# A change to a kernel

A Trainium2 kernel in Tile. Each change is traced through the code before it is run; then its result is given, and at the end why.

## The inputs

From the reference program:

~~~python
kernel_name = 'mk_seq_preln_d2_jaxref_r8_b7c2e4'
~~~

The reference program's inputs, by name, type and shape:

~~~text
L0_attn_x: float32 [8, 1024, 128]
L0_attn_Wq: float32 [256, 128]
L0_attn_Wkv_down: float32 [64, 128]
L0_attn_Wk_up: float32 [256, 64]
L0_attn_Wv_up: float32 [256, 64]
L0_attn_Wo: float32 [128, 256]
L0_ffn_gate_w: float32 [14, 128]
L0_ffn_w1: float32 [14, 128, 256]
L0_ffn_b1: float32 [14, 256]
L0_ffn_w2: float32 [14, 256, 128]
L0_ffn_b2: float32 [14, 128]
L1_attn_Wq: float32 [128, 128]
L1_attn_Wk: float32 [128, 128]
L1_attn_Wv: float32 [128, 128]
L1_attn_Wo: float32 [128, 128]
L1_ffn_router_w: float32 [8, 128]
L1_ffn_W1: float32 [8, 128, 512]
L1_ffn_b1: float32 [8, 512]
L1_ffn_W2: float32 [8, 512, 128]
L1_ffn_b2: float32 [8, 128]
~~~

## The kernel

This version passes the check below. Parts that the changes do not touch are left out, as marked.

~~~python
from contextlib import ExitStack
from types import SimpleNamespace
import concourse.bass as bass
import concourse.tile as tile
from concourse import mybir
from concourse._compat import with_exitstack
F32 = mybir.dt.float32
BF16 = mybir.dt.bfloat16
U32 = mybir.dt.uint32
AF = mybir.ActivationFunctionType
ALU = mybir.AluOpType
AX = mybir.AxisListType
# ... lines 13 to 16 left out
D = 128
# ... lines 18 to 67 left out
):
# ... lines 69 to 132 left out
    def looked_up(table, nt, engine, top):
        held = {}
        def value(j):
            if j not in held:
                n = min(6, nt - j)
                _, values = nc.values_load_multi_w_load_instructions(
                    table[0:1, j:j + n], engines=[engine], min_val=0, max_val=top,
# ... lines 140 to 142 left out
            return held.pop(j)
# ... lines 144 to 157 left out
    with ExitStack() as ph:
        wts = ph.enter_context(tc.tile_pool(name="a_w", bufs=1))
# ... lines 160 to 165 left out
            engines={mybir.EngineType.PE, mybir.EngineType.DVE, mybir.EngineType.Activation}
        ))
        def pinned(f, *args, **kw):
            return tc.keep_in_program_order(f(*args, **kw))
        wkd_sb = wts.tile([R0, D], F32, name="wkd_sb")
        nc.scalar.dma_start(out=wkd_sb, in_=wkd)
        wku_sb = wts.tile([R0, 2 * P], F32, name="wku_sb")
        nc.scalar.dma_start(out=wku_sb, in_=wku)
        wq_sb = wts.tile([P, 2 * P], F32, name="wq_sb")
        nc.scalar.dma_start(out=wq_sb, in_=wq)
        wvu_sb = wts.tile([R0, 8 * HD0], F32, name="wvu_sb")
        nc.scalar.dma_start(out=wvu_sb, in_=wvu)
        wo0_sb = wts.tile([P, 2, D], F32, name="wo0_sb")
        nc.scalar.dma_start(out=wo0_sb, in_=wo0.rearrange("(g p) d -> p g d", p=P))
        gate_sb = wts.tile([P, E0], F32, name="gate_sb")
        nc.scalar.dma_start(out=gate_sb, in_=gate)
        ones_h = wts.tile([P, P], BF16, name="ones_h")
        nc.gpsimd.memset(ones_h, 1.0)
        wk_sb, wv_sb = (wts.tile([D, 8 * HD0], F32, name=name) for name in ("wk_sb", "wv_sb"))
        def load_rest():
            for b in range(1, NB):
                pinned(nc.sync.dma_start, out=xs[b], in_=x[b].rearrange("(c p) d -> p c d", p=P))
            pinned(nc.sync.dma_start, out=blob, in_=blob0)
            nil = work.tile([P, TI0 * D], F32, name="nil", tag="nums", bufs=1)
            pinned(nc.gpsimd.memset, nil, 0.0)
            pinned(
                nc.gpsimd.dma_start,
                out=rows_in[:E0 * REG0, :].rearrange("(e r) d -> e r d", e=E0)[:, :TW0, :].rearrange(
                    "e (p i) d -> p e (i d)", i=TI0
                ),
                in_=nil.unsqueeze(1).to_broadcast([P, E0, TI0 * D]),
            )
            pinned(
                nc.gpsimd.dma_start,
                out=rows_in[E0 * REG0:, :].rearrange("(p i) d -> p (i d)", i=TI0), in_=nil,
            )
        vs, outs = {}, {}
        qTs, kTs, nmps, nbs = {}, {}, {}, {}
        def bank(shape=(P, BLK), name="big"):
            return big.tile(list(shape), F32, name=name, tag="big")
        class Norm:
            def __init__(self, b, c0, n, xn, xt):
                self.b, self.c0, self.n, self.xn, self.xt = b, c0, n, xn, xt
                self.off = stat0.tile([P, n], F32, name=f"off{n}", bufs=3)
                self.st = stat0.tile([P, n, 6], F32, name=f"bnst{n}", bufs=2)
            def stats(self, i, n=2):
                for j in range(i, i + n):
                    nc.vector.bn_stats(self.st[:, j, :], xs[self.b][:, self.c0 + j, :])
                for j in range(i, i + n):
                    nc.vector.bn_aggr(mvs[self.b][:, self.c0 + j, :], self.st[:, j, :])
            def power(self):
                cs = slice(self.c0, self.c0 + self.n)
                ve = stat0.tile([P, self.n], F32, name=f"ve{self.n}")
                nc.vector.tensor_scalar(ve, mvs[self.b][:, cs, 1], LN_EPS, None, ALU.add)
                pinned(nc.gpsimd.tensor_tensor, rstds[self.b][:, cs], ve, mhalf[:, :self.n], ALU.pow)
            def offset(self):
                cs = slice(self.c0, self.c0 + self.n)
                nc.vector.scalar_tensor_tensor(
                    self.off, mvs[self.b][:, cs, 0], -1.0, rstds[self.b][:, cs], ALU.mult, ALU.mult
                )
            def scaled(self, i, shared=False):
                for j in (i, i + 1):
                    c = self.c0 + j
                    if shared and j % 2:
                        nc.vector.tensor_scalar(
                            self.xn[:, c, :], xs[self.b][:, c, :], mvs[self.b][:, c, 0:1],
                            rstds[self.b][:, c:c + 1], ALU.subtract, ALU.mult,
                        )
                        continue
                    nc.scalar.activation(
                        self.xn[:, c, :], xs[self.b][:, c, :], AF.Identity, bias=self.off[:, j:j + 1],
                        scale=rstds[self.b][:, c:c + 1],
                    )
            def turned(self, i, n=CPK):
                tp = bank((P, n, P), "tp")
                for j in range(n):
                    nc.tensor.transpose(tp[:, j, :], self.xn[:, self.c0 + i + j, :], ident)
                c = self.c0 + i
                nc.scalar.copy(self.xt[:, c * P:(c + n) * P], tp.rearrange("p c t -> p (c t)"))
        def combined_weights():
# ... lines 246 to 253 stand in the diff
                vs[b] = work.tile([P, CPB, 8 * HD0], F32, name="v")
            for i in range(2):
                c = 2 * c2 + i
                nc.tensor.matmul(
                    ps[:, i, :], lhsT=xT[b][:, c * P:(c + 1) * P], rhs=wv_sb, start=True, stop=True
                )
            nc.scalar.copy(vs[b][:, 2 * c2:2 * c2 + 2, :], ps)
        def project(n, of_k, h):
            b, g = divmod(n, 2)
            if n not in kTs:
                qTs[n] = work.tile([P, T], F32, name="qT", bufs=3)
                kTs[n] = work.tile([P, T], F32, name="kT", bufs=3)
            dst, w = (kTs, wk_sb) if of_k else (qTs, wq_sb)
            cols = slice(h * BLK, (h + 1) * BLK)
            ps = bank(name="prj")
            nc.tensor.matmul(ps, lhsT=w[:, g * P:(g + 1) * P], rhs=xT[b][:, cols], start=True, stop=True)
            nc.scalar.copy(dst[n][:, cols], ps)
        def largest(n, qc, kb, hp, pools=(big, big)):
            if n not in nmps:
                nmps[n] = stat0.tile([P, 4, CPB, 2], F32, name="nmp")
                nbs[n] = work.tile([P, T], BF16, name="nb")
            for h, pool in zip((2 * hp, 2 * hp + 1), pools):
                r = slice(32 * h, 32 * h + 32)
                ps = pool.tile([P, BLK], F32, name="big" if pool is big else "st")
                nc.tensor.matmul(
                    ps, lhsT=qTs[n][r, qc * P:(qc + 1) * P], rhs=kTs[n][r, kb * BLK:(kb + 1) * BLK],
                    start=True, stop=True,
                )
                nc.vector.tensor_reduce(nmps[n][:, h, qc, kb:kb + 1], ps, AX.X, ALU.max, negate=True)
        spreading = []
        def spread(n, qb):
            nm = stat0.tile([P, 4, CPK], F32, name="nm")
            spreading.append((n, qb, nm))
            nc.vector.tensor_reduce(nm, nmps[n][:, :, qb * CPK:(qb + 1) * CPK, :], AX.X, ALU.min)
        def spread_rows():
            n, qb, nm = spreading.pop(0)
            ps = bank(name="nmt")
            nc.tensor.transpose(ps[:4 * CPK, :P], nm.rearrange("p h c -> p (h c)"), ident)
            parts = [stat0.tile([4 * CPK, P], BF16, name=f"part{i}") for i in range(3)]
            rest = stat0.tile([4 * CPK, P], F32, name="rest_m")
            nc.vector.tensor_copy(parts[0], ps[:4 * CPK, :P])
            nc.vector.tensor_tensor(rest, ps[:4 * CPK, :P], parts[0], ALU.subtract)
            nc.vector.tensor_copy(parts[1], rest)
            nc.vector.tensor_tensor(parts[2], rest, parts[1], ALU.subtract)
# ... lines 298 to 304 stand in the diff
        def scores(n, qb, kc, heads, e):
            cols = slice(qb * BLK, (qb + 1) * BLK)
            for h, pool in heads:
                r = slice(32 * h, 32 * h + 32)
                r3 = slice(32 * h, 32 * h + 3)
                st = pool.tile([P, BLK], F32, name="st" if pool is sc else "big")
                nc.tensor.matmul(st, lhsT=ones_h[r3, :], rhs=nbs[n][r3, cols], start=True, stop=False)
                nc.tensor.matmul(
                    st, lhsT=kTs[n][r, kc * P:(kc + 1) * P], rhs=qTs[n][r, cols], start=False, stop=True
                )
                nc.scalar.activation(e[:, h, :], st, AF.Exp, scale=SCALE0)
        vds, tops = {}, []
        def weigh(n, qb, kc, e, den, half=None):
            b, g = divmod(n, 2)
            key = (n, qb, den)
            if kc == (1 if den else 0):
                vds[key] = pvd.tile([P, BLK], F32, name="den" if den else "num")
            cols = slice(0, BLK) if half is None else slice(half * BLK // 2, (half + 1) * BLK // 2)
            for h in range(4):
                c0 = (4 * g + h) * HD0
                nc.tensor.matmul(
                    vds[key][32 * h:32 * h + 32, cols],
                    lhsT=ones[:, :HD0] if den else vs[b][:, kc, c0:c0 + HD0], rhs=e[:, h, cols],
                    start=kc == (1 if den else 0), stop=kc == CPB - 1 and half != 0,
                )
        def settle(n, qb, pieces):
            b, g = divmod(n, 2)
            if (b, 0) not in outs:
                outs[b, 0] = work.tile([P, 2, T], F32, name="outT", bufs=1)
            out_b, top = outs[b, 0], tops.pop(0)
            s = work.tile([P, BLK], F32, name="dens", bufs=1)
            nc.scalar.copy(s, vds.pop((n, qb, True)))
            w = BLK // pieces
            def divide(i):
                cols = slice(i * w, (i + 1) * w)
                nc.vector.reciprocal(s[:, cols], s[:, cols])
                pinned(
                    nc.gpsimd.tensor_tensor,
                    out_b[:, g, qb * BLK + i * w:qb * BLK + (i + 1) * w], top[:, cols], s[:, cols], ALU.mult,
                )
            return [lambda i=i: divide(i) for i in range(pieces)]
        def numerator(n, qb):
            s = work.tile([P, BLK], F32, name="nums", bufs=1)
            nc.scalar.copy(s, vds.pop((n, qb, False)))
            tops.append(s)
        moving = []
        restart = wts.tile([P, E0, CPB + 1], F32, name="restart")
        nc.gpsimd.memset(restart, 1.0)
        nc.gpsimd.memset(restart[:, :, 0], 0.0)
        class Finish:
            def __init__(self, b, c0, n):
                self.b, self.c0, self.n = b, c0, n
                self.shape = [P, n, E0]
                self.flat = "p c e -> p (c e)"
            def project(self, i, n=CPK):
                b, c0 = self.b, self.c0 + i
                ps = bank((P, n, D), "op")
                for j in range(n):
                    c = c0 + j
                    for g in range(2):
                        nc.tensor.matmul(
                            ps[:, j, :], lhsT=outs[b, 0][:, g, c * P:(c + 1) * P], rhs=wo0_sb[:, g, :],
                            start=g == 0, stop=g == 1,
                        )
                xv = xs[b][:, c0:c0 + n, :]
                nc.vector.tensor_tensor(xv, ps, xv, ALU.add)
            def norm(self):
                b = self.b
                if (b, 1) not in outs:
                    outs[b, 1] = work.tile([P, CPB, D], F32, name="xn2", bufs=2)
                    xT[b] = work.tile([P, T], F32, name="xT")
                self.xn = outs[b, 1]
                return Norm(b, self.c0, self.n, self.xn, xT[b])
            def tile(self, name, shape=None, **kw):
                return stat0.tile([P, CPB, *(shape or self.shape)[2:]], F32, name=name, **kw)[:, :self.n]
            def logits(self):
                lg = bank(self.shape, "lg")
                for j in range(self.n):
                    c = self.c0 + j
                    nc.tensor.matmul(
# ... lines 385 to 413 left out
            def third(self):
                cand = self.tile("cand")
                nc.vector.tensor_tensor(
                    cand, self.rest, self.top2.unsqueeze(2).to_broadcast(self.shape), ALU.is_lt
                )
                nc.vector.tensor_tensor(cand, cand, self.indices(), ALU.max)
                self.cand = cand
            def fourth(self):
                self.oh2 = self.choose(1, self.cand)
            def exponential2(self):
                self.e2 = self.tile("e2", [P, self.n])
                nc.scalar.activation(self.e2, self.top2, AF.Exp)
            def softmax(self):
                self.p1, self.p2 = (self.tile(name, [P, self.n]) for name in ("p1", "p2"))
                nc.vector.tensor_reduce(self.p1, self.ex, AX.X, ALU.add)
                nc.vector.reciprocal(self.p1, self.p1)
                nc.vector.tensor_tensor(self.p2, self.e2, self.p1, ALU.mult)
            def weights(self):
                s = self.tile("s12", [P, self.n])
                nc.vector.tensor_tensor(s, self.p1, self.p2, ALU.add)
                nc.vector.tensor_scalar(s, s, 1e-10, None, ALU.max)
                nc.vector.reciprocal(s, s)
                for k, p in enumerate((self.p1, self.p2)):
                    nc.vector.tensor_tensor(shares[:, k, self.b, self.c0:self.c0 + self.n], p, s, ALU.mult)
            def count(self):
                n = self.n
                both, ahead = (
                    stat0.tile([P, E0, CPB + 1], F32, name=name, bufs=1) for name in ("both", "ahead")
                )
                if n < CPB:
                    nc.vector.memset(both, 0.0)
                nc.vector.tensor_copy(both[:, :, 0], counts)
                nc.vector.tensor_tensor(
                    both[:, :, 1:n + 1].rearrange("p e c -> p c e"), self.oh1, self.oh2, ALU.add
                )
                flat = "p e c -> p (e c)"
                nc.vector.tensor_tensor_scan(
                    ahead.rearrange(flat), restart.rearrange(flat), both.rearrange(flat), 0.0, ALU.mult, ALU.add
                )
                nc.vector.tensor_copy(counts, ahead[:, :, CPB])
                self.both, self.ahead = both[:, :, 1:n + 1], ahead[:, :, :n]
            def rank(self):
                ps = bank([P, E0, self.n], "rk")
                nc.tensor.matmul(
                    ps.rearrange("p e c -> p (e c)"), lhsT=below, rhs=self.both, start=True, stop=False
                )
                nc.tensor.matmul(
                    ps.rearrange("p e c -> p (e c)"), lhsT=ones, rhs=self.ahead, start=False, stop=True
                )
                self.picks = []
                for oh in (self.oh1, self.oh2):
                    pick = self.tile("cand")
                    nc.vector.tensor_tensor(pick, ps.rearrange("p e c -> p c e"), oh, ALU.mult)
                    self.picks.append(pick)
            def places(self):
                n, b, c0 = self.n, self.b, self.c0
                ats = [stat0.tile([P, CPB], U32, name=f"at{k}") for k in range(2)]
                for k in range(2):
                    mine = ranks[:, k, b, c0:c0 + n]
                    nc.vector.tensor_reduce(mine, self.picks[k], AX.X, ALU.add)
                    to = self.tile("to", [P, n])
                    nc.vector.scalar_tensor_tensor(
                        to, chosen[:, k, b, c0:c0 + n], float(UNIT * REG0), mine, ALU.mult, ALU.add
                    )
                    nc.vector.tensor_scalar(ats[k][:, :n], to, float(TW0), None, ALU.add)
                xn = self.xn
                def move(j, k):
                    ins = nc.gpsimd.indirect_dma_start(
                        out=rows_in, out_offset=bass.IndirectOffsetOnAxis(ap=ats[k][:, j:j + 1], axis=0),
                        in_=xn[:, c0 + j, :], in_offset=None,
                    )
                    tc.declare_no_dep(ins.ins, group="rows_in", reason="rows are distinct")
                    tc.add_to_no_dep_group("rows_in", ins.ins)
                    tc.keep_in_program_order(ins)
                moving.extend(lambda j=j, k=k: move(j, k) for k in range(2) for j in range(n))
            def choice(self):
                return [
                    self.logits, self.first, self.exponentials, self.second, self.third, self.fourth,
                    self.exponential2, self.count, self.rank, self.places, self.softmax, self.weights,
                ]
# ... lines 494 to 499 stand in the diff
            n, qb = blocks[j // HALVES]
            i = j % HALVES
            largest(n, qb * CPK + i // 4, (i // 2) % 2, 1 - i % 2, **kw)
# ... lines 503 to 509 stand in the diff
        for f in norms:
            f.offset()
# ... lines 512 to 524 stand in the diff
            elif j == HALVES + 1:
                spread_rows()
            if j >= 4 and j % 2 == 0 and beside:
                beside.pop(0)()
        todo = {h: [] for h in range(STEPS)}
        for h, piece in enumerate(beside):
            todo[h].append(piece)
        def at(h, f, *args):
            todo[h].append(lambda: f(*args))
        def normalised(h0, norm, stats, power, offset, scaled, turned):
            for i, h in enumerate(stats):
                at(h0 + h, lambda i=i: norm[0].stats(2 * i))
            at(h0 + power, lambda: norm[0].power())
            at(h0 + offset, lambda: norm[0].offset())
            for i, h in enumerate(scaled):
                at(h0 + h, lambda i=i: norm[0].scaled(2 * i))
            for i, h in enumerate(turned):
                at(h0 + h, lambda i=i: norm[0].turned(CPK * i))
        def start_norm(b, norms):
            xn = work.tile([P, CPB, D], F32, name="xn", bufs=1)
            xT[b] = work.tile([P, T], F32, name="xT")
            norms.append(Norm(b, 0, CPB, xn, xT[b]))
        def prepare(b):
            h0, norm = 64 * (b - 1), []
            at(h0, start_norm, b, norm)
            normalised(h0, norm, (0, 2, 4, 6), 6, 10, (11, 12, 13, 14), (13, 16))
            for (of_k, i), h in zip(((True, 0), (False, 0), (True, 1), (False, 1)), (20, 21, 24, 25)):
                at(h0 + h, project, 2 * b, of_k, i)
            for i, h in enumerate((32, 33, 36, 37)):
                at(h0 + h, values, b, i)
            h1 = h0 + (64 if b < NB - 1 else 48)
            for (of_k, i), h in zip(((True, 0), (False, 0), (True, 1), (False, 1)), (0, 1, 4, 5)):
                at(h1 + h, project, 2 * b + 1, of_k, i)
        def complete(b):
            h0, f, norm = 64 * (b + 1), Finish(b, 0, CPB), []
            at(h0 + 8, f.project, 0)
            at(h0 + 17, f.project, CPK)
            at(h0 + 10, lambda: norm.append(f.norm()))
            normalised(h0, norm, (12, 14, 20, 22), 22, 26, (27, 28, 29, 30), (29, 32))
            hs = (36, 38, 37, 42, 46, 50, 47, 54, 56, 58, 62, 66)
            if b == NB - 2:
                hs = (33, 34, 34, 38, 39, 40, 40, 41, 42, 43, 44, 45)
            for h, piece in zip(hs, f.choice()):
                at(h0 + h, piece)
        def last_half():
            h0, f, norm = 64 * (NB - 1), Finish(NB - 1, 0, CPK), []
            at(h0 + 46, f.project, 0)
            at(h0 + 46, lambda: norm.append(f.norm()))
            normalised(h0, norm, (47, 47), 47, 48, (48, 49), (50,))
            for h, piece in zip((51, 52, 53, 53, 54, 55, 55, 56, 57, 58, 59, 60), f.choice()):
                at(h0 + h, piece)
        for b in range(NB):
            if b:
                complete(b - 1)
            if b + 1 < NB:
# ... lines 580 to 585 stand in the diff
                for hp in range(2):
                    quiet = h + LEAD >= STEPS
                    if hp == 0:
                        e = work.tile([P, 4, BLK], F32, name="e", bufs=4)
# ... lines 590 to 595 stand in the diff
                        if weighing is not None:
                            weigh(*weighing, den=False, half=hp)
                            if hp == 1 and weighing[2] == CPB - 1:
                                numerator(*weighing[:2])
                    elif hp == 0:
                        weigh(*weighing, den=False)
                    elif summing is not None:
                        weigh(*summing, den=True)
                        if summing[2] == CPB - 1:
                            dividing = settle(*summing[:2], pieces=8)
                            dividing.pop(0)()
                    for _ in range(2 if quiet else h % 2):
                        if dividing:
                            dividing.pop(0)()
                    if kc % 2 == 1 and hp == 1:
                        for i in range(4):
                            if not quiet:
                                pinned(nc.gpsimd.tensor_tensor, first[:, i, :], first[:, i, :], e[:, i, :], ALU.add)
                            elif h < STEPS - 1:
                                nc.vector.tensor_tensor(first[:, i, :], first[:, i, :], e[:, i, :], ALU.add)
                    if hp == 1:
                        weighing = (n, qb, kc, e)
                        if kc % 2 == 0:
                            first = e
                        else:
                            summing = (n, qb, kc, first)
                    if moving and (quiet or h % 4 == 2):
                        moving.pop(0)()
                    if not quiet and h % HALVES == (HALVES - 1 - LEAD) % HALVES:
                        spread(*blocks[(h + LEAD) // HALVES])
                    if spreading and h % HALVES == (HALVES + 1 - LEAD) % HALVES:
                        spread_rows()
                    for piece in todo.pop(h):
                        piece()
                    h += 1
        n, qb = blocks[-1]
        weigh(n, qb, CPB - 2, first, den=True)
        weigh(*weighing, den=True)
        weigh(*weighing, den=False)
        f = Finish(NB - 1, CPK, CPK)
        norm = f.norm()
        s = work.tile([P, BLK], F32, name="dens", bufs=1)
        num, den = (vds.pop((n, qb, d)) for d in (False, True))
        for i in range(CPK + 1):
            if i < CPK:
                cols = slice(i * P, (i + 1) * P)
                nc.vector.reciprocal(s[:, cols], den[:, cols])
                nc.vector.tensor_tensor(
                    outs[NB - 1, 0][:, n % 2, qb * BLK + i * P:qb * BLK + (i + 1) * P], num[:, cols], s[:, cols],
                    ALU.mult,
                )
            if i:
                f.project(i - 1, 1)
                norm.stats(i - 1, 1)
        norm.power()
        norm.offset()
        for i in range(0, CPK, 2):
            norm.scaled(i, shared=True)
        norm.turned(0)
        for piece in f.choice():
            piece()
        for piece in moving:
            piece()
    wts1 = ctx.enter_context(tc.tile_pool(name="c_w", bufs=1, side="right"))
    wq1_sb = wts1.tile([P, D], F32, name="wq1_sb")
    wkv_sb = wts1.tile([P, 2 * D], F32, name="wkv1_sb")
    wo_sb = wts1.tile([P, 2, D], F32, name="wo1_sb")
    router_sb = wts1.tile([P, E1], F32, name="router_sb")
    low = wts1.tile([SUB, 2, SUB], BF16, name="low")
    later = wts1.tile([SUB, SUB], BF16, name="later")
    no_state = wts1.tile([P, H1 * VW], F32, name="no_state")
    restart1 = wts1.tile([P, E1, CPB + 1], F32, name="restart1")
    vas = [wts1.tile([P, PAIR * H1, 2, 16], F32, name=f"va{i}") for i in range(4)]
    nil1 = wts1.tile([P, TI0, RW1], F32, name="nil1")
    counts1 = keep.tile([P, E1], F32, name="counts1")
    rows1 = dram.tile([ROWS1, RW1], F32, name="rows1")
    def load_layer1():
        nc.sync.dma_start(out=wq1_sb, in_=wq1)
        nc.sync.dma_start(out=wkv_sb, in_=wkv1)
        nc.sync.dma_start(out=wo_sb, in_=wo1)
# ... lines 676 to 702 left out
    with ExitStack() as ph:
# ... lines 704 to 723 left out
        def turn(t):
# ... lines 725 to 728 left out
            nc.scalar.copy(xt, ps.rearrange("p i t -> p (i t)"))
# ... lines 730 to 740 left out
            ps = py_ps.tile([P, TI0, D], F32, name="py")
# ... lines 742 to 769 left out
                    to = work.tile([P, half], F32, name="to", bufs=1)
# ... lines 771 to 779 left out
        ):
# ... lines 781 to 783 left out
            t = ahead.pop(0)
            ready = [(t, turn(t))]
            for j in range(NT0):
# ... lines 787 to 790 left out
                if ahead:
                    t = ahead.pop(0)
                    ready.append((t, turn(t)))
                (t, xt), w = ready.pop(0), weights.pop(0)
                made.append((j, t, w, hidden0(w, xt)))
                if len(made) > 1:
                    output0(*made.pop(0))
# ... lines 798 to 806 left out
            output0(*made.pop(0))
# ... lines 808 to 813 left out
    with ExitStack() as ph:
# ... lines 815 to 853 left out
        def normalise(dst, p):
            off, rs = norms.pop(p)
# ... lines 856 to 867 left out
        def behind_within(ins):
            if products:
                behind(ins, products.pop(), mybir.DependencyClass.Sync)
# ... lines 871 to 902 left out
        def transposed(dst, src):
# ... lines 904 to 906 left out
            nc.scalar.copy(dst, tp.rearrange("p c t -> p (c t)"))
# ... lines 908 to 910 left out
        def front_transposed(p):
            xTs[p] = xt = work.tile([P, TP], F32, name="xTp", bufs=3)
            transposed(xt, xns.pop(p))
        def front_project(p):
            qks[p] = qk = work.tile([P, 2, TP], F32, name="qk", bufs=4)
            ps = pm.tile([P, 2, TP], F32, name="qk_ps", tag="pm")
            for i, w in enumerate((wq1_sb, wkv_sb[:, :D])):
# ... lines 918 to 922 left out
        def keys_values(p):
            ps = pm.tile([P, 2, PAIR, D], F32, name="kv_ps", tag="pm")
            xt = xTs.pop(p)
# ... lines 926 to 932 left out
            for s in range(2):
                r = slice(SUB * s, SUB * s + SUB)
                nc.scalar.copy(
                    vas[p % 4][r, :, s, :HD1], ps[r, 0].rearrange("p c (h m) -> p (c h) m", h=H1)
                )
            nc.scalar.copy(kk, ps[:, 1])
# ... lines 939 to 983 left out
        def within(p):
            oT = pm.tile([P, PAIR, 2, 2, SUB], F32, name="oT", tag="pm")
            am = ams.pop(p)
# ... lines 987 to 997 left out
            nc.scalar.copy(oTs[p], oT.rearrange("p c r l t -> p c r (l t)"))
        def turned(p):
            os_[p] = o = pm.tile([P, PAIR, 2, 4, 2, VW], F32, name="o", tag="pm")
            oT = oTs.pop(p)
            for i in range(PAIR):
                for _, s in halves():
                    cols = slice(i * P + SUB * s, i * P + SUB * s + SUB)
                    state = states.pop((p, i, s)).rearrange("p (l r g m) -> p l r g m", l=2, r=2, g=4)
# ... lines 1006 to 1015 left out
        def divide(p):
            o = os_.pop(p)
# ... lines 1018 to 1030 left out
        def att_transposed(p):
# ... lines 1032 to 1036 left out
            nc.scalar.copy(atts[p], tp.rearrange("p c (l t) -> p c l t", l=2))
        def project_out(p):
            attT = atts.pop(p)
            py = pm.tile([P, PAIR, D], F32, name="py", tag="pm")
# ... lines 1041 to 1130 left out
        def move(row, at, c):
# ... lines 1132 to 1138 left out
            last = next(
                i for i in reversed(nc.cur_bb.bb.instructions) if i.engine == ins.engine and i.name not in moves
# ... lines 1141 to 1150 left out
        def scatter(n):
            for _ in range(n):
                if moving:
                    moving.pop(0)()
# ... lines 1155 to 1173 left out
        def pieces(t, slot):
            for f in slots.pop((t, slot), ()):
# ... lines 1176 to 1275 left out
    with ExitStack() as ph:
# ... lines 1277 to 1279 left out
        def tiles1(main, first, last):
# ... lines 1281 to 1324 left out
                ps = py_ps.tile([P, TI0, D], F32, name="py")
# ... lines 1326 to 1331 left out
                at = work.tile([P, TI0], U32, name="to", bufs=4)
# ... lines 1333 to 1347 left out
            ):
                made, ahead = [], [fetch1(j) for j in range(first, min(first + 4, last))]
                t = ahead.pop(0)
                ready = [(t, stage1(first), turn1(t))]
                for j in range(first, last):
                    if j + 4 < last:
                        ahead.append(fetch1(j + 4))
                    if ahead:
                        t = ahead.pop(0)
                        ready.append((t, stage1(j + 1), turn1(t)))
                    t, w, xt = ready.pop(0)
                    made.append((t, w, hidden1(w, xt)))
                    if len(made) > 1:
                        output1(*made.pop(0))
                output1(*made.pop(0))
# ... lines 1363 to 1390 left out
        ps = psum.tile([P, E1], F32, name="pc", tag="pc")
        nc.tensor.matmul(ps, lhsT=ones, rhs=n, start=True, stop=True)
# ... lines 1393 to 1408 left out
    before = psum.tile(full, F32, name="pc", tag="pc")
    nc.tensor.matmul(before.rearrange(flat), lhsT=v.below, rhs=at.rearrange(flat), start=True, stop=True)
# ... lines 1411 to 1426 left out
    to = res.tile([P, NCHUNK], F32, name="to_d")
# ... lines 1428 to 1449 left out
        py = psum.tile([P, CPK, D], F32, name="py")
# ... lines 1451 to 1543 left out
~~~

## The check

Each version is built for the chip and then run in the instruction-level simulator with its race detector on. The run must end, and the outputs must be finite and agree with the reference within bounds. A version can fail by a data race, a semaphore race, a deadlock, NaN or inf, wrong values, a read of memory that it has not written, or a refusal by the build. The simulator fills memory that was never written with NaN and refuses most reads of bytes that still belong to an earlier tile. Tile gives a tile its slot at its first write; tiles of one tag take their slots in the order in which the code first writes them, while other ready work may be reordered; a deadlock over slots is found when the kernel is built.

## Change 1, to the kernel above

~~~diff
--- before.py
+++ after.py
@@ -246,8 +246,7 @@
             ps = bank((P, 2, 8 * HD0), "lat")
             for i, w in enumerate((wku_sb, wvu_sb)):
                 nc.tensor.matmul(ps[:, i, :], lhsT=wkd_sb, rhs=w, start=True, stop=True)
-            nc.scalar.copy(wk_sb, ps[:, 0, :])
-            nc.scalar.copy(wv_sb, ps[:, 1, :])
+            return [lambda w=w, i=i: nc.scalar.copy(w, ps[:, i, :]) for i, w in enumerate((wk_sb, wv_sb))]
         def values(b, c2):
             ps = bank((P, 2, 8 * HD0), "val")
             if c2 == 0:
@@ -298,7 +297,8 @@
             for i in range(3):
                 for h in range(4):
                     row = 32 * h + i
-                    nc.sync.dma_start(
+                    engine = (nc.scalar, nc.sync, nc.gpsimd)[i] if (n, qb) == blocks[0] else nc.sync
+                    engine.dma_start(
                         out=nbs[n][row:row + 1, qb * BLK:(qb + 1) * BLK].rearrange("o (c t) -> o c t", c=CPK),
                         in_=parts[i][CPK * h:CPK * (h + 1), :],
                     )
@@ -494,6 +494,7 @@
         blocks = [(n, qb) for n in range(2 * NB - 2) for qb in range(2)]
         blocks += [(2 * NB - 2, 0), (2 * NB - 1, 0), (2 * NB - 2, 1), (2 * NB - 1, 1)]
         LEAD = 24
+        START = 19
         HALVES = 16
         STEPS = len(blocks) * HALVES
         def smax_step(j, **kw):
@@ -503,7 +504,7 @@
         xn = work.tile([P, CPB, D], F32, name="xn", bufs=1)
         xT[0] = work.tile([P, T], F32, name="xT")
         norms = [Norm(0, c0, CPK, xn, xT[0]) for c0 in (0, CPK)]
-        combined_weights()
+        weights_ready = combined_weights()
         for f in norms:
             f.stats(0, CPK)
             f.power()
@@ -512,13 +513,14 @@
             for i in range(0, CPK, 2):
                 f.scaled(i, shared=True)
             f.turned(0)
+            weights_ready.pop(0)()
         for of_k, h in ((False, 0), (True, 0), (True, 1)):
             project(0, of_k, h)
         load_rest()
         beside = [lambda: project(0, False, 1)]
         beside += [lambda c2=c2: values(0, c2) for c2 in range(CPB // 2)]
         beside += [lambda of_k=of_k, h=h: project(1, of_k, h) for h in range(2) for of_k in (True, False)]
-        for j in range(LEAD):
+        for j in range(START):
             smax_step(j, pools=(big, sc))
             if j == HALVES - 1:
                 spread(*blocks[0])
@@ -580,6 +582,7 @@
                 prepare(b + 1)
         last_half()
         weighing, summing, dividing = None, None, []
+        late_steps = list(range(START, LEAD))
         h = 0
         for n, qb in blocks:
             for kc in range(CPB):
@@ -590,6 +593,8 @@
                     if not quiet:
                         scores(n, qb, kc, ((2 * hp, sc), (2 * hp + 1, sc)), e)
                         smax_step(h + LEAD)
+                        if late_steps and h % 2:
+                            smax_step(late_steps.pop(0))
                     elif hp == 0:
                         scores(n, qb, kc, ((0, sc), (2, big), (1, sc), (3, big)), e)
                     if kc % 2 == 0:
~~~

### Trace

1. The diff, in order.
 - Hunk 1: `combined_weights` returns two lambdas that copy `ps[:, i, :]` (one "big" PSUM bank, name "lat") into `wk_sb` and `wv_sb`. Before, the copies were made inside it.
 - Hunk 2: in `spread_rows`, the twelve row DMAs into `nbs[n]` for `blocks[0]` go to scalar, sync and gpsimd by `i`. All other blocks stay on sync.
 - Hunk 3: `START = 19` is added beside `LEAD = 24`.
 - Hunk 4: `weights_ready` holds the returned list.
 - Hunk 5: one pop of `weights_ready` after each norm's `turned(0)`. The opening loop becomes `range(START)`.
 - Hunk 6: `late_steps = list(range(START, LEAD))`, so 19 to 23.
 - Hunk 7: in the main loop, after `smax_step(h + LEAD)`, odd `h` also runs one late step. This touches `nmps`, the "big" tag, `qTs` and `kTs`.

2. Hunk 1, closures. `lambda w=w, i=i: nc.scalar.copy(w, ps[:, i, :])` binds `w` and `i` by default arguments, and `ps` is local to the one call. The first pop fills `wk_sb`, the second `wv_sb`. There are two norms, `for c0 in (0, CPK)`, so two pops. The first reader of `wk_sb` is `project(0, True, 0)`, after both pops. `wv_sb` is first read by `values(0, 0)` in `beside`, later still. ScalarE may read PSUM and write SBUF in F32. The names are written before they are read.

3. Does the longer life of "lat" starve the "big" tag? The order of first writes is lat, tp of norm 0, tp of norm 1, then the project banks. The last read of lat is the second copy, which comes after the copy out of the second tp. With one slot the first tp would already wait on lat, whose release needs a copy written later. With two slots the second tp takes the bank of the first, which the first `nc.scalar.copy(self.xt...)` releases. The `bufs` of `big` is in lines left out. Two row-maximum banks and others rotate through it in the passing version, and nothing printed shows a single slot, so no deadlock can be shown here.

4. Hunk 2, legality. `parts[i]` and `nbs[n]` are both BF16, so no DMA casts. Source and destination are SBUF, neither is PSUM, and no transpose is asked for, so gpsimd is allowed. The twelve destination rows `32 * h + i` are distinct. The readers are the matmuls `rhs=nbs[n][r3, cols]`, ordered by Tile's semaphores whichever queue issues. The Trainium skill's page on DMA states that DMAs on different queues are not ordered among themselves; here no two touch the same bytes. The condition `(n, qb) == blocks[0]` uses the pair popped from `spreading`, which is (0, 0) at the call for j = 17. This closes.

5. Hunk 5, the opening loop. With 19 trips, j runs 0 to 18. j = 15 (`HALVES - 1`) spreads `blocks[0]` after steps 0 to 15 have filled its chunks. j = 17 (`HALVES + 1`) calls `spread_rows`. Both still happen.
 The `beside` pops fall at j = 4, 6, ..., 18: eight. With HALVES = 16 and two `hp` per `kc`, CPB is 8, so `beside` has 1 + 4 + 4 = 9 entries. One is left: the last, `project(1, False, 1)`. Is it lost? `for h, piece in enumerate(beside): todo[h].append(piece)` puts it into `todo[0]`, run at h = 0. It writes columns 512 to 1023 of `qTs[1]`, first needed for block (1, 1), whose steps start at j = 48, h = 24. So it arrives in time.

6. Hunk 7, which late step runs when. `h` starts at 0 and rises by one per `hp`, so odd `h` means `hp == 1`. Trips:
 - h = 0: `smax_step(24)`, no late step.
 - h = 1: 25, then late 19.
 - h = 3: 27, then late 20.
 - h = 5: 29, then late 21.
 - h = 7: 31, then late 22.
 - h = 9: 33, then late 23.
 After h = 9 the list is empty. All are far from `quiet`, so every late step runs.

7. When is the result of these steps consumed? Steps 16 to 31 all belong to `blocks[1]` = (0, 1). The consumer is `if not quiet and h % HALVES == (HALVES - 1 - LEAD) % HALVES: spread(*blocks[(h + LEAD) // HALVES])`. (16 - 1 - 24) % 16 = (-9) % 16 = 7. At h = 7, (7 + 24) // 16 = 1, so `spread(0, 1)` is called at h = 7, further down the same trip. By then steps 16 to 18, 24 to 31 and 19 to 22 have been issued. Step 23 has not; it is issued at h = 9.

8. Does the reduction read what step 23 writes? For j = 23, i = 7: `largest(0, 4 + 7 // 4, (7 // 2) % 2, 1 - 7 % 2)` is qc = 5, kb = 1, hp = 0. It writes `nmps[0][:, h, 5, 1:2]` for heads 0 and 1. `spread(0, 1)` reads `nmps[n][:, :, qb * CPK:(qb + 1) * CPK, :]` = `nmps[0][:, :, 4:8, :]`, all four heads and both kb. That range includes heads 0 and 1, chunk 5, kb 1.

9. Could another line have filled those elements? `nmps[0]` is created at the first `largest` by `stat0.tile([P, 4, CPB, 2], F32, name="nmp")` with no memset, and each (hp, qc, kb) comes from exactly one step. For i = 0 to 15, (i // 4, (i // 2) % 2, 1 - i % 2) are sixteen distinct triples. Nothing else printed writes the tile, and it is the first tile of its tag. Two elements per partition are therefore unwritten when the reduce reads them.

10. Can Tile reorder step 23 ahead? The reduce is traced before the write of step 23, so the tracked dependency is write after read: the write waits for the reduce. Every schedule keeps the reduce first. This also means there is no race, only a read of bytes no instruction has written.

11. What follows from the read. The bytes are filled with NaN, so `nm` for chunk 5 of heads 0 and 1 is built from them. `spread_rows` at h = 9 ((16 + 1 - 24) % 16 = 9) transposes `nm` through the PE, splits it into three BF16 parts and feeds `nbs[0]`, then `scores(0, 1, ...)` and the exponential from h = 16. The unwritten read in the reduce comes earlier.

12. Remaining place: late step pools. `smax_step(late_steps.pop(0))` uses the default `(big, big)`, two more banks on odd trips, released by their own `tensor_reduce`. The operands `qTs[0]` and `kTs[0]` are complete; n = 0 is in use until h = 31. This adds no fault.

13. Weighing. Hunks 1, 2 and 5 show no printed fault. The certain fault on every schedule is the late list ending at h = 9 while its reader `spread(*blocks[1])` stands at h = 7. The forecast is a refusal or failure at the `tensor_reduce` of `spread(0, 1)` reading never-written elements of `nmps[0]`, with NaN as the form it would take if the read itself were let through.

Verdict before the run: it reads memory that it has not written, or goes out of bounds (chance of passing: 3 in 100).

### Result

The version read memory that it had not written, or went out of bounds.

~~~text
RuntimeError: Attempt to read data for sbuf tensor nmp_226 (id: 60) accessed memory that's partially uninitialized
~~~

## Trying a fix

Steps 7 to 9 of the trace found this: `nmp_226` is `nmps[0]`, partly uninitialized because late step 23 runs at h = 9 and `spread(0, 1)` at h = 7. This repair issues steps 19 to 23 by h = 7; dropping the parity test keeps `START` at 19.

~~~diff
--- before.py
+++ after.py
@@ -594,5 +594,5 @@
                         scores(n, qb, kc, ((2 * hp, sc), (2 * hp + 1, sc)), e)
                         smax_step(h + LEAD)
-                        if late_steps and h % 2:
+                        if late_steps:
                             smax_step(late_steps.pop(0))
                     elif hp == 0:
~~~

Late steps 19 to 23 now run at h = 0 to 4, so all sixteen steps of block (0, 1) are written before the reduction at h = 7. Their operands are projected in the opening. Each trip up to h = 4 takes two more "big" banks, which their own reductions release, so no slot deadlock is expected. The remaining risk is a fault of the new DMA queues or deferred copies that the first failure hid. Chance of passing: 90 in 100.

The patched version passed the check.

The run confirms that issuing the late steps at h = 0 to 4 removes the unwritten read; the patched version was not run on a chip. It cures the fault. It gives up the spacing over odd trips. `START = 20` with the parity test kept would also do by the count, with step 23 at h = 7, before the `spread`. No run tested the moved queues or deferred copies alone.

## Why change 1 failed

A reduction may be traced only after every step that fills its range, since Tile orders accesses by the code and cannot make a later write feed an earlier read. The rule comes from the code order and the check's stated refusal of unwritten memory. Before the change, `range(LEAD)` put these steps ahead of the main loop.

A chip would be affected too (not run): the reduce takes leftover SBUF bytes into the exponent shift. A very negative leftover could drive the exponentials to zero, while a harmless one could cancel in the division.

The trace in hindsight. Step 7 decided it, with steps 8 and 9 showing that the reduce reads what step 23 alone writes.

Step 3 left open the `bufs` of `big`, which stands in left-out lines. The patched version keeps the `combined_weights` and `weights_ready` lines, so that order builds. Its pass also covers, for this check, the moved queues of hunk 2 and the leftover `beside` piece, though none of them was tested alone.

To carry over. When steps of a software-pipelined loop are deferred into a later loop at a slower rate, count the trip of the last deferred step and compare it with the trip at which their shared result is reduced.
